# A change to a kernel

A Trainium2 kernel in Tile for eight cores. Each change is traced through the code before it is run; then its result is given, and at the end why.

## The inputs

From the reference program:

~~~python
kernel_name = 'mk_vit_tower_postln_d1_tok_img768_r4_138674'
~~~

The reference program's inputs, by name, type and shape, before any split over the cores:

~~~text
x: bfloat16 [8, 3, 512, 192]
L0_tok_freq_bands: bfloat16 [6]
L0_tok_W: bfloat16 [192, 6912]
L0_attn_w_qkv: bfloat16 [576, 192]
L0_attn_b_qkv: bfloat16 [576]
L0_attn_w_proj: bfloat16 [192, 192]
L0_attn_b_proj: bfloat16 [192]
L0_ffn_gate_w: bfloat16 [8, 192]
L0_ffn_w13: bfloat16 [8, 1024, 192]
L0_ffn_w2: bfloat16 [8, 192, 512]
L0_ffn_norm_w: bfloat16 [8, 192]
~~~

## The kernel

This version passes the check below. Parts that the changes do not touch are left out, as marked.

~~~python
from contextlib import nullcontext
import numpy as np
import concourse.bass as bass
from concourse import mybir
from concourse.kernels.custom_comms.mesh import tile_mesh_allgather_device
dt = mybir.dt
A = mybir.AluOpType
AF = mybir.ActivationFunctionType
AX = mybir.AxisListType
ET = mybir.EngineType
BF, F16, F32, I32 = dt.bfloat16, dt.float16, dt.float32, dt.int32
R8 = ("core_a", "core_b", "hbm")
ALL = [list(range(8))]
CAP = 1280.0
SLOTS = 64
SINSCALE = 6.2831845 / 65536.0
def input_shard_spec():
    return {
        "x": (R8, None, None, None),
        "L0_tok_W": (R8, None),
        "L0_ffn_w13": (R8, None, None),
        "L0_ffn_w2": (R8, None, None),
        "L0_ffn_norm_w": (R8, None),
    }
def kernel(tc, ins, outs):
    nc = tc.nc
    V, S, G, T, Y = nc.vector, nc.scalar, nc.gpsimd, nc.tensor, nc.sync
    out = outs[0]
    with tc.sbuf_pool(name="cst", bufs=1) as cst, tc.sbuf_pool(name="wk", bufs=2) as wk, \
            tc.psum_pool(name="big", bufs=2) as pbig, tc.psum_pool(name="sm", bufs=4) as psm:
        def C(shape, d, name):
            return cst.tile(shape, d, name=name)
        def W(shape, d, name, bufs=2):
            return wk.tile(shape, d, name=name, bufs=bufs)
        def SM(shape, d):
            return psm.tile(shape, d, name="sm")
        def BIG(shape=(128, 2, 512), d=F32):
            return pbig.tile(list(shape), d, name="big")
# ... lines 39 to 45 left out
        S.dma_start(out=w_r[:], in_=ins["L0_tok_W"][:, 6144:6912])
        Y.dma_start(out=x_s[:, 0:2, :], in_=xv[:, 0:2, :])
        S.dma_start(out=fqb[:], in_=ins["L0_tok_freq_bands"][:].partition_broadcast(128))
# ... lines 49 to 55 left out
        G.affine_select(out=idf[:], in_=idf[:], compare_op=A.not_equal, fill=1.0, base=0, pattern=[[-1, 128]], channel_multiplier=1)
# ... lines 57 to 63 left out
        hTa = C([128, 512], F16, "hTa")
        hTb = C([65, 512], F16, "hTb")
        oTa = C([128, 512], F16, "oTa")
        oTb = C([65, 512], F16, "oTb")
# ... lines 68 to 79 left out
        h32 = C([128, 4, 192], F32, "h32")
        wpa = C([128, 192], BF, "wpa")
        wpb = C([65, 192], BF, "wpb")
        PCS = [[0], [1, 2], [3, 4, 5]]
        mine = [C([128, 216 * len(p)], BF, f"wmine{k}") for k, p in enumerate(PCS)]
        ev = [C([128, 8, 216 * len(p)], BF, f"WT{k}") for k, p in enumerate(PCS)]
        WT = [e[:].rearrange("p r (j o) -> p r j o", o=24) for e in ev]
        WI = {i: (k, q) for k, p in enumerate(PCS) for q, i in enumerate(p)}
        dum = C([1, 1], F32, "dum")
        G.memset(dum[:], 0.0)
        deferred = []
        def x_transposes(hf):
            hs = slice(256 * hf, 256 * hf + 256)
            pa = BIG([128, 4, 256], BF)
# ... lines 94 to 101 left out
            if hf == 0:
                S.copy(xT[:, 0:2, hs], pa[:, 0:2, :])
                V.tensor_copy(xT[:, 2:4, hs], pa[:, 2:4, :])
                V.tensor_copy(xT[:, 4, hs], pb[:])
            else:
                deferred.append(lambda: (V.tensor_copy(xT[:, 0:4, hs], pa[:]), V.tensor_copy(xT[:, 4, hs], pb[:])))
        def w_piece(pc):
            ps = SM([128, 9 * len(PCS[pc]), 24], BF)
            for q, i in enumerate(PCS[pc]):
                for s in range(2):
                    T.transpose(ps[:, 9 * q + 4 * s:9 * q + 4 * s + 4, :].rearrange("p j o -> p (j o)"), wv[:, 6 * s + i, :], idb[0:96, 0:96])
            for q, i in enumerate(PCS[pc]):
                for s in range(2):
                    T.transpose(ps[64 * s:64 * s + 64, 9 * q + 8, :], wr[:, 6 * s + i, :], idb[0:24, 0:24])
            if pc == 2:
                return lambda: V.tensor_copy(mine[pc][:], ps[:].rearrange("p j o -> p (j o)"))
            S.copy(mine[pc][:], ps[:].rearrange("p j o -> p (j o)"))
        def phase(hf, i, pool):
            hs = slice(256 * hf, 256 * hf + 256)
            ph = W([128, 9, 256], I32, "ph", 3)
            V.tensor_scalar(ph[:, 0:4, :], xT[:, 0:4, hs], fq[:, i:i + 1], None, A.mult)
            if not pool:
                V.tensor_scalar(ph[:, 4:8, :], xT[:, 0:4, hs], fq[:, i:i + 1], 16384.0, A.mult, A.add)
                V.tensor_scalar(ph[:, 8, :], xT[:, 4, hs], fq[:, i:i + 1], off[:, 0:1], A.mult, A.add)
            else:
                V.tensor_scalar(ph[:, 4:6, :], xT[:, 0:2, hs], fq[:, i:i + 1], 16384.0, A.mult, A.add)
                G.tensor_scalar(ph[:, 6:8, :], xT[:, 2:4, hs], fq[:, i:i + 1], 16384.0, A.mult, A.add)
                G.tensor_scalar(ph[:, 8, :], xT[:, 4, hs], fq[:, i:i + 1], off[:, 0:1], A.mult, A.add)
            return ph
        sins = []
        def sin(c, ph):
            ft = W([128, 9, 256], F16, "ft", 4)
            lo = ph[:].rearrange("p a b -> p (a b)").bitcast(dt.int16).rearrange("p (a b t) -> p a b t", t=2, b=256)[:, :, :, 0]
            if c == 0:
                parts = [(slice(0, 4), slice(0, 256)), (slice(4, 9), slice(0, 256))]
            elif c == 11:
                parts = [(slice(0, 9), slice(0, 128)), (slice(0, 9), slice(128, 256))]
            else:
                parts = [(slice(0, 9), slice(0, 256))]
            for a, b in parts:
                sins.append(S.activation(ft[:, a, b], lo[:, a, b], AF.Sin, scale=SINSCALE).ins)
            return ft
        def tok_mm(acc, i, ft, tts=(0, 1)):
            for tt in tts:
                for j in range(9):
                    T.matmul(acc[:, tt, :], lhsT=ft[:, j, 128 * tt:128 * tt + 128], rhs=WT[WI[i][0]][:, :, 9 * WI[i][1] + j, :],
                             start=(i == 0 and j == 0 and tt == 0), stop=(i == 5 and j == 8), skip_group_check=True)
        hlo = C([128, 4, 192], F16, "hlo")
        h16s = {}
        def h_evac(hf, acc, tts=(0, 1)):
            if hf not in h16s:
                h16s[hf] = W([128, 2, 192], F16, "h16")
            h16 = h16s[hf]
            for tt in tts:
                V.tensor_copy(h16[:, tt, :], acc[:, tt, :])
            return h16
        def h_tr(hf, h16):
            hs = slice(256 * hf, 256 * hf + 256)
            ph = SM([128, 2, 256], F16)
            for tt in range(2):
                T.transpose(ph[:, 0, 128 * tt:128 * tt + 128], h16[:, tt, 0:128], idh[:])
                T.transpose(ph[0:64, 1, 128 * tt:128 * tt + 128], h16[:, tt, 128:192], idh[:])
            return lambda: (V.tensor_copy(hTa[:, hs], ph[:, 0, :]), V.tensor_copy(hTb[0:64, hs], ph[0:64, 1, :]))
        def qk_mm(ps, w, qd, hs):
            hsl = slice(12 * w + 4 * qd, 12 * w + 4 * qd + 4)
            T.matmul(ps, lhsT=qwa[:, hsl, :].rearrange("p a b -> p (a b)"), rhs=hTa[:, hs], start=True, stop=False)
            T.matmul(ps, lhsT=qwb[:, hsl, :].rearrange("p a b -> p (a b)"), rhs=hTb[:, hs], start=False, stop=True)
        def qkv_qk(hf, w, q0, q1):
            hs = slice(256 * hf, 256 * hf + 256)
            ps = SM([128, q1 - q0, 256], F32)
            for qd in range(q0, q1):
                qk_mm(ps[:, qd - q0, :], w, qd, hs)
            def evac():
                if w:
                    V.tensor_copy(qkT[:, 2, q0:q1, hs], ps[:])
                else:
                    for k in range(2):
                        V.tensor_scalar(qkT[:, k, q0:q1, hs], ps[:], em[:, k:k + 1], None, A.mult)
            return evac
        def qkv_v(hf, acc):
            for tt in range(2):
                t = 2 * hf + tt
                ts = slice(128 * t, 128 * t + 128)
                ps = SM([128, 12, 17], F32)
                T.matmul(ps[:], lhsT=hTa[:, ts], rhs=qwa[:, 24:36, 0:17], start=True, stop=False)
                T.matmul(ps[:], lhsT=hTb[:, ts], rhs=qwb[:, 24:36, 0:17], start=False, stop=True)
                V.tensor_copy(Vt[:, t, :, 0:17], ps[:])
            V.tensor_copy(h32[:, 2 * hf:2 * hf + 2, :], acc[:])
            G.tensor_tensor(hlo[:, 2 * hf:2 * hf + 2, :], h32[:, 2 * hf:2 * hf + 2, :], h16s[hf][:], A.subtract)
        def prep_attn():
            pa = SM([128, 36, 16], BF)
            pb = SM([64, 36, 16], BF)
            for j in range(6):
                T.transpose(pa[:, 6 * j:6 * j + 6, :].rearrange("p a b -> p (a b)"), wq_s[:, j, 0:128], idb[0:96, 0:96])
                T.transpose(pb[:, 6 * j:6 * j + 6, :].rearrange("p a b -> p (a b)"), wq_s[:, j, 128:192], idb[0:96, 0:96])
            return lambda: (V.tensor_copy(qwa[:, :, 0:16], pa[:]), V.tensor_copy(qwb[0:64, :, 0:16], pb[:]))
        def prep_proj():
            pa = SM([128, 192], BF)
            pb = SM([64, 192], BF)
            for j in range(2):
                T.transpose(pa[:, 96 * j:96 * j + 96], wp_s[:, j, 0:128], idb[0:96, 0:96])
                T.transpose(pb[:, 96 * j:96 * j + 96], wp_s[:, j, 128:192], idb[0:96, 0:96])
            return lambda: (V.tensor_copy(wpa[:], pa[:]), V.tensor_copy(wpb[0:64, :], pb[:]))
        exps = []
        main = [True]
        groups = [(a, kp, hp) for a in range(2) for kp in range(2) for hp in range(6)]
        Sq, Pq, O = [], [], []
        def attn_s(a, kp, hp):
            qs = slice(256 * a, 256 * a + 256)
            Sx = BIG([128, 2, 2, 256])
            qd, k = hp // 2, hp % 2
            for kk in range(2):
                kt = 2 * kp + kk
                for j in range(2):
                    p0 = 64 * j
                    T.matmul(Sx[:, j, kk, :], lhsT=qkT[p0:p0 + 64, 2, qd, 128 * kt:128 * kt + 128],
                             rhs=qkT[p0:p0 + 64, k, qd, qs], start=True, stop=True, tile_position=(p0, 0))
            return Sx
        def attn_e(Sx):
            P = W([128, 2, 2, 256], BF, "P", 8)
            with tc.issue_after(sins[-1]) if main[0] else nullcontext():
                exps.append(S.activation(P[:].rearrange("p a b c -> p (a b c)"), Sx[:].rearrange("p a b c -> p (a b c)"), AF.Exp, scale=0.25).ins)
            return P
        def new_o():
            return SM([128, 2, 256], F32), SM([128, 256], F32)
        def attn_pv(g):
            a, kp, hp = groups[g]
            qd = hp // 2
            for kk in range(2):
                kt = 2 * kp + kk
                for j in range(4):
                    o = O[a][0][32 * j:32 * j + 32, qd, :] if qd < 2 else O[a][1][32 * j:32 * j + 32, :]
                    T.matmul(o, lhsT=Vt[:, kt, 4 * qd + j, :], rhs=Pq[g + j % 2][:, j // 2, kk, :],
                             start=(kp == 0 and kk == 0 and qd != 1), stop=(kp == 1 and kk == 1), skip_group_check=True, tile_position=(0, 32 * j))
        chunks = [(hf, i) for hf in range(2) for i in range(6)]
        idh = C([128, 128], F16, "idh")
# ... lines 238 to 248 left out
        msk = C([128, 4, 10], BF, "msk")
        def small_loads():
            Y.dma_start(out=qwb[64:65, :, 0:16], in_=ins["L0_attn_b_qkv"][:].rearrange("(a h d) -> a h d", a=1, d=16))
            Y.dma_start(out=wpb[64:65, :], in_=ins["L0_attn_b_proj"][:].unsqueeze(0))
            nwv = ins["L0_ffn_norm_w"][:, :].flatten().unsqueeze(1)
            Y.dma_start(out=g_s[:], in_=ins["L0_ffn_gate_w"][:, :])
            Y.dma_start(out=bp_s[:], in_=ins["L0_attn_b_proj"][:].rearrange("(j p) -> p j", p=96))
            Y.dma_start(out=nwa[:], in_=nwv[0:128, :])
            for k in range(2):
                Y.dma_start(out=nwb[64 * k:64 * k + 64, :], in_=nwv[128:192, :])
        def late_loads(after):
            lds = [Y.dma_start(out=w13_s[:], in_=ins["L0_ffn_w13"][:, :, :].flatten().rearrange("(m p c) -> p m c", m=8, p=128)),
                   Y.dma_start(out=w2_s[:], in_=ins["L0_ffn_w2"][:, :, :].flatten().rearrange("(j p h) -> p j h", p=96, h=512))]
            for ld in lds:
                tc.add_manual_dep(ld.ins, after.name, mybir.DependencyInfo(mybir.DependencyClass.Sync, mybir.DependencyReason.DATA), reason="after the W exchange")
            pid = Y.partition_id()
            tab = np.zeros((8, 8, 8), np.float32)
            for r in range(8):
                tab[r, :r, :] = 1.0
            ltab = nc.inline_tensor(tab.reshape(8, 64))
            Y.dma_start(out=ltm[:].rearrange("p r e -> p (r e)"), in_=ltab[bass.ds(pid, 1), :].partition_broadcast(128).rearrange("p a f -> p (a f)"))
        def late_consts():
            G.memset(ones[:], 1.0)
            G.memset(ut[:], 1.0)
            G.affine_select(out=ut[:], in_=ut[:], compare_op=A.is_gt, fill=0.0, base=0, pattern=[[1, 128]], channel_multiplier=-1)
            G.memset(uti[:], 1.0)
            G.affine_select(out=uti[:], in_=uti[:], compare_op=A.is_ge, fill=0.0, base=0, pattern=[[1, 128]], channel_multiplier=-1)
            G.iota(iota[:], pattern=[[1, SLOTS]], base=1, channel_multiplier=0, allow_small_or_imprecise_dtypes=True)
        EW1 = C([128, 8, 1536], F16, "EW1")
        EW2 = C([128, 8, 768], F16, "EW2")
        def prep_gate():
# ... lines 280 to 285 left out
            G.tensor_copy(wpx[:, :, 192], bp_s[:])
            V.tensor_reduce(gm[:], g_s[:], AX.X, A.add)
            V.tensor_scalar(gm[:], gm[:], 1.0 / 192.0, None, A.mult)
            V.tensor_scalar(gc[:], g_s[:], gm[:, 0:1], None, A.subtract)
            yield
            V.tensor_copy(gs3[:, 0, :], gc[:])
            V.tensor_tensor(gr[:], gc[:], gs3[:, 0, :], A.subtract)
            V.tensor_copy(gs3[:, 1, :], gr[:])
            V.tensor_tensor(gs3[:, 2, :], gr[:], gs3[:, 1, :], A.subtract)
            yield
            pg = SM([128, 2, 8], F32)
            T.transpose(pg[:, 0, :], gc[:, 0:128], idf[0:8, 0:8])
            T.transpose(pg[0:64, 1, :], gc[:, 128:192], idf[0:8, 0:8])
            pj = SM([96, 2, 3, 8], BF)
            for j in range(2):
                for k in range(3):
                    T.transpose(pj[:, j, k, :], gs3[:, k, 96 * j:96 * j + 96], idb[0:8, 0:8])
            yield
            gj = C([96, 2, 24], BF, "gj")
            V.tensor_copy(gj[:], pj[:].rearrange("p j k e -> p j (k e)"))
            V.tensor_copy(gha[:, 0:8], pg[:, 0, :])
            V.tensor_copy(ghb[0:64, 0:8], pg[0:64, 1, :])
            V.tensor_tensor(gha[:, 8:16], pg[:, 0, :], gha[:, 0:8], A.subtract)
            V.tensor_tensor(ghb[0:64, 8:16], pg[0:64, 1, :], ghb[0:64, 0:8], A.subtract)
            yield
            pw = SM([128, 2, 24], F32)
            for j in range(2):
                T.matmul(pw[:, 0, :], lhsT=wpx[:, j, 0:128], rhs=gj[:, j, :], start=(j == 0), stop=(j == 1), skip_group_check=True)
            for j in range(2):
                T.matmul(pw[0:65, 1, :], lhsT=wpx[:, j, 128:193], rhs=gj[:, j, :], start=False, stop=(j == 1), skip_group_check=True)
            yield
            wsum = C([128, 2, 8], F32, "wsum")
            V.tensor_reduce(wsum[:, 0, :], pw[:, 0, :].rearrange("p (k e) -> p e k", e=8), AX.X, A.add)
            V.tensor_reduce(wsum[0:65, 1, :], pw[0:65, 1, :].rearrange("p (k e) -> p e k", e=8), AX.X, A.add)
            V.tensor_copy(wga[:, 0:8], wsum[:, 0, :])
            V.tensor_copy(wgb[:, 0:8], wsum[0:65, 1, :])
            V.tensor_tensor(wga[:, 8:16], wsum[:, 0, :], wga[:, 0:8], A.subtract)
            V.tensor_tensor(wgb[:, 8:16], wsum[0:65, 1, :], wgb[:, 0:8], A.subtract)
        def prep_ffn():
            me = W([128, 2304], F16, "ft", 4)
            ps = SM([128, 8, 128], BF)
            for m in range(8):
                T.transpose(ps[:, m, :], w13_s[:, m, 0:128], idb[:])
            V.tensor_scalar(me[:, 0:1024], ps[:].rearrange("p a b -> p (a b)"), nwa[:, 0:1], None, A.mult)
            yield
            ps = SM([128, 4, 128], BF)
            for m in range(8):
                p0 = 64 * (m // 4)
                T.transpose(ps[p0:p0 + 64, m % 4, :], w13_s[:, m, 128:192], idb[:])
            V.tensor_scalar(me[:, 1024:1536], ps[:].rearrange("p a b -> p (a b)"), nwb[:, 0:1], None, A.mult)
            yield
            ps = SM([128, 4, 192], BF)
            for k in range(4):
                for j in range(2):
                    T.transpose(ps[:, k, 96 * j:96 * j + 96], w2_s[:, j, 128 * k:128 * k + 128], idb[0:96, 0:96])
            V.tensor_copy(me[:, 1536:2304], ps[:].rearrange("p a b -> p (a b)"))
            with tc.collective(replica_groups=ALL, shared_outs=[EW1[:], EW2[:]], sems=2) as cc:
                i1 = cc.remote_dma_broadcast_einops(EW1[:], me[:, 0:1536], remote_sem=cc.sems[0], repeat="R p f -> S p R f")
                i2 = cc.remote_dma_broadcast_einops(EW2[:], me[:, 1536:2304], remote_sem=cc.sems[1], repeat="R p f -> S p R f")
                cc.wait_inc(cc.sems[0], i1, acquire=[EW1[:]])
                cc.wait_inc(cc.sems[1], i2, acquire=[EW2[:]])
            yield
            for hf in range(2):
                yield
                hs = slice(256 * hf, 256 * hf + 256)
                ph = SM([128, 2, 256], F16)
                for tt in range(2):
                    T.transpose(ph[:, 0, 128 * tt:128 * tt + 128], hlo[:, 2 * hf + tt, 0:128], idh[:])
                    T.transpose(ph[0:64, 1, 128 * tt:128 * tt + 128], hlo[:, 2 * hf + tt, 128:192], idh[:])
                V.tensor_copy(hLa[:, hs], ph[:, 0, :])
                V.tensor_copy(hLb[:, hs], ph[0:64, 1, :])
            yield
            V.tensor_reduce(vb[:, 0:1], Vt[:, :, :, 0:16], AX.XYZ, A.max, apply_absolute_value=True)
            V.tensor_scalar(vb[:, 0:1], vb[:, 0:1], 16.0, None, A.is_lt)
        hLa = C([128, 512], F16, "hLa")
        hLb = C([64, 512], F16, "hLb")
        wga = C([128, 16], F16, "wga")
        wgb = C([65, 16], F16, "wgb")
        gha = C([128, 16], F16, "gha")
        ghb = C([65, 16], F16, "ghb")
        vb = C([128, 2], F32, "vb")
        def rsqrt(v, n, name):
            ti = W([128, n], I32, name + "_i")
            y = W([128, n], F32, name + "_y")
            q = W([128, n], F32, name + "_q")
            V.tensor_scalar(ti[:], v.bitcast(I32), 1, None, A.logical_shift_right)
            V.tensor_scalar(y[:].bitcast(I32), ti[:], -1.0, 1597463007.0, A.mult, A.add)
            for _ in range(2):
                V.scalar_tensor_tensor(q[:], y[:], -0.5, y[:], A.mult, A.mult)
                V.tensor_tensor(q[:], q[:], v, A.mult)
                V.scalar_tensor_tensor(y[:], q[:], 1.5, y[:], A.add, A.mult)
            return y
        x1 = C([128, 4, 192], F32, "x1")
        wgt = C([128, 4, 8], F32, "wgt")
        z = C([128, 4, 256], F16, "z")
        zg = W([128, 2, 2, 8, 2 * SLOTS], F16, "ph", 3)
        Pm = W([128, 2, 8, 2 * SLOTS], F16, "ft", 4)
        def post_half(a):
            qs = slice(256 * a, 256 * a + 256)
            tl = slice(2 * a, 2 * a + 2)
            o16 = W([128, 2, 12, 16], F16, "o16")
            rec = W([128, 2, 12], F32, "rec")
            zs = W([128, 2, 12], F32, "zsum")
            oU = W([128, 3, 256], F16, "oU")
            V.tensor_scalar(oU[:, 0:2, :], O[a][0][:], 0.0625, None, A.mult)
            yield
            pt = SM([128, 2, 12, 32], F16)
            def norm(q0, q1):
                hh = slice(4 * q0, 4 * q1)
                for qt in range(2):
                    for qd in range(q0, q1):
                        T.transpose(pt[:, qt, 4 * qd:4 * qd + 4, :].rearrange("p h d -> p (h d)"), oU[:, qd, 128 * qt:128 * qt + 128], idh[:])
                V.tensor_copy(zs[:, :, hh], pt[:, :, hh, 16])
                V.reciprocal(rec[:, :, hh], zs[:, :, hh])
                V.tensor_tensor(o16[:, :, hh, :], pt[:, :, hh, 0:16], rec[:, :, hh].unsqueeze(3).to_broadcast([128, 2, 4 * (q1 - q0), 16]), A.mult)
            norm(0, 2)
            yield
            V.tensor_scalar(oU[:, 2, :], O[a][1][:], 0.0625, None, A.mult)
            yield
            norm(2, 3)
            yield
            po = SM([128, 2, 256], F16)
            for qt in range(2):
                ov = o16[:, qt].rearrange("p h d -> p (h d)")
                T.transpose(po[:, 0, 128 * qt:128 * qt + 128], ov[:, 0:128], idh[:])
                T.transpose(po[0:64, 1, 128 * qt:128 * qt + 128], ov[:, 128:192], idh[:])
            V.tensor_copy(oTa[:, qs], po[:, 0, :])
            V.tensor_copy(oTb[0:64, qs], po[0:64, 1, :])
            yield
            yv = W([128, 2, 192], F32, "yv")
            st = W([128, 2, 6], F32, "st")
            mv = W([128, 2, 2], F32, "mv")
            lr = W([128, 2, 8], F32, "lr")
            m8 = W([128, 2, 8], F32, "m8")
            ps = SM([128, 2, 256], F32)
            for qt in range(2):
                ts = slice(256 * a + 128 * qt, 256 * a + 128 * qt + 128)
                terms = [(oTa, wga, 16), (oTb, wgb, 16), (hTa, gha, 16), (hTb, ghb, 16), (hLa, gha, 8), (hLb, ghb, 8)]
                for k, (l, r, n) in enumerate(terms):
                    T.matmul(ps[:, qt, 192:192 + n], lhsT=l[:, ts], rhs=r[0:l.shape[0], 0:n], start=(qt == 0 and k == 0), stop=(k == 5), skip_group_check=True)
            for qt in range(2):
                ts = slice(256 * a + 128 * qt, 256 * a + 128 * qt + 128)
                T.matmul(ps[:, qt, 0:192], lhsT=oTa[:, ts], rhs=wpa[:], start=False, stop=False, skip_group_check=True)
                T.matmul(ps[:, qt, 0:192], lhsT=oTb[:, ts], rhs=wpb[:], start=False, stop=True, skip_group_check=True)
            V.tensor_reduce(lr[:], ps[:, :, 192:208].rearrange("p q (s e) -> p q e s", e=8), AX.X, A.add)
            for qt in range(2):
                V.max(out=m8[:, qt, :], in_=lr[:, qt, :])
            V.tensor_tensor(msk[:, tl, 0:8], lr[:], m8[:, :, 1:2].to_broadcast([128, 2, 8]), A.is_ge)
            V.tensor_tensor(yv[:], ps[:, :, 0:192], h32[:, tl, :], A.add)
            for qt in range(2):
                V.bn_stats(st[:, qt, :], yv[:, qt, :])
            for qt in range(2):
                V.bn_aggr(mv[:, qt, :], st[:, qt, :])
            yield
            pq = SM([128, 2, 8], F32)
            T.matmul(pq[:], lhsT=uti[:], rhs=msk[:, tl, 0:8], start=True, stop=True)
            sl = W([128, 2, 8], BF, "sl")
            V.tensor_tensor(sl[:], pq[:], msk[:, tl, 0:8], A.mult)
            for qt in range(2):
                V.tensor_tensor(Pm[:, a, :, SLOTS * qt:SLOTS * qt + SLOTS], iota[:].unsqueeze(1).to_broadcast([128, 8, SLOTS]), sl[:, qt, :].unsqueeze(2).to_broadcast([128, 8, SLOTS]), A.is_equal)
            bz = W([128, 4], F32, "bz")
            V.tensor_reduce(bz[:, 0:1], zs[:].rearrange("p a h -> p (a h)"), AX.X, A.max)
            V.tensor_reduce(bz[:, 1:2], zs[:].rearrange("p a h -> p (a h)"), AX.X, A.min)
            V.tensor_reduce(bz[:, 2:3], sl[:].rearrange("p a e -> p (a e)"), AX.X, A.max)
            V.tensor_scalar(bz[:, 0:1], bz[:, 0:1], 3750.0, None, A.is_lt)
            V.tensor_scalar(bz[:, 1:2], bz[:, 1:2], 0.0625, None, A.is_gt)
            V.tensor_scalar(msk[:, 2 * a, 9:10], bz[:, 2:3], float(SLOTS) + 0.5, None, A.is_lt)
            V.tensor_tensor(bz[:, 0:1], bz[:, 0:1], bz[:, 1:2], A.mult)
            V.tensor_tensor(msk[:, 2 * a, 8:9], bz[:, 0:1], vb[:, 0:1], A.mult)
            ve = W([128, 2, 2], F32, "ve")
            V.tensor_scalar(ve[:, 0, :], mv[:, :, 1], 1e-5, None, A.add)
            V.tensor_scalar(ve[:, 1, :], mv[:, :, 1], 1.0 + 0.25e-6, 0.25e-11, A.mult, A.add)
            rs = rsqrt(ve[:].rearrange("p a b -> p (a b)"), 4, "r1")
            for qt in range(2):
                t = 2 * a + qt
                V.tensor_scalar(z[:, t, 0:192], yv[:, qt, :], mv[:, qt, 0:1], rs[:, 2 + qt:3 + qt], A.subtract, A.mult)
                V.tensor_copy(z[:, t, 192:256], z[:, t, 128:192])
            for qt in range(2):
                t = 2 * a + qt
                G.tensor_scalar(x1[:, t, :], yv[:, qt, :], mv[:, qt, 0:1], rs[:, qt:qt + 1], A.subtract, A.mult)
            yield
            for qt in range(2):
                t = 2 * a + qt
                for k in range(2):
                    pg = SM([128, 8, SLOTS], F32)
                    T.matmul(pg[:], lhsT=z[:, t, 128 * k:128 * k + 128], rhs=Pm[:, a, :, SLOTS * qt:SLOTS * qt + SLOTS], start=True, stop=True)
                    if k == 0:
                        V.tensor_copy(zg[:, a, k, :, SLOTS * qt:SLOTS * qt + SLOTS], pg[:])
                    else:
                        S.copy(zg[:, a, k, :, SLOTS * qt:SLOTS * qt + SLOTS], pg[:])
                yield
            mid = W([128, 2], F32, "mid")
            V.tensor_tensor(mid[:], m8[:, :, 0], m8[:, :, 1], A.add)
            dl = W([128, 2, 8], F32, "dl")
            V.scalar_tensor_tensor(dl[:], mid[:].unsqueeze(2).to_broadcast([128, 2, 8]), -0.5, lr[:], A.mult, A.add)
            for qt in range(2):
                S.activation(dl[:, qt, :], dl[:, qt, :], AF.Tanh, scale=rs[:, qt:qt + 1])
            V.scalar_tensor_tensor(wgt[:, tl, :], dl[:], 1.0, msk[:, tl, 0:8], A.add, A.mult)
        cw = C([128, 4, 8], F32, "cw")
        pos = C([128, 4, 8], F32, "pos")
        bs = C([128, 8, 8], F32, "bs")
        base = C([128, 8], F32, "base")
        cwb = C([128, 4, 8], F16, "cwb")
        cnt = C([128, 10], F32, "cnt")
        fl = C([1, 2], F32, "fl")
        fli = C([1, 2], I32, "fli")
        sc1 = C([128, 4], F32, "sc1")
        allc = C([128, 8, 10], F32, "allc")
        Pw = W([128, 2, 8, 2 * SLOTS], F16, "ft", 4)
        def counts():
            pc = SM([128, 10], F32)
            for t in range(4):
                T.matmul(pc[:], lhsT=ones[:], rhs=msk[:, t, :], start=(t == 0), stop=(t == 3))
            V.tensor_copy(cnt[:], pc[:])
            tile_mesh_allgather_device(tc, allc[:], cnt[:], "R p f -> S p R f", replica_groups=ALL)
        def route():
            pp = SM([128, 8], F32)
            for t in range(4):
                T.matmul(pp[:], lhsT=ut[:], rhs=msk[:, t, 0:8], start=(t == 0), stop=(t == 3))
            V.tensor_copy(pos[:, 0, :], pp[:])
            for t in range(3):
                V.tensor_tensor(pos[:, t + 1, :], pos[:, t, :], msk[:, t, 0:8], A.add)
            yield
            if main[0]:
                V.tensor_reduce(fl[:], allc[0:1, :, 8:10].rearrange("p r e -> p e r"), AX.X, A.min)
                V.tensor_copy(fli[:], fl[:])
            V.tensor_tensor(bs[:], allc[:, :, 0:8], ltm[:], A.mult)
            V.tensor_reduce(base[:], bs[:].rearrange("p r e -> p e r"), AX.X, A.add)
            V.tensor_scalar(base[:], base[:], -1.0, CAP, A.mult, A.add)
            V.tensor_tensor(pos[:], pos[:], base[:].unsqueeze(1).to_broadcast([128, 4, 8]), A.is_lt)
            V.scalar_tensor_tensor(cw[:], pos[:], 0.5, wgt[:], A.mult, A.mult)
            V.tensor_reduce(sc1[:], cw[:], AX.X, A.add)
            V.tensor_scalar(sc1[:], sc1[:], 1.0, None, A.add)
            V.tensor_copy(cwb[:], cw[:])
            for t in range(4):
                if t % 2 == 0:
                    yield
                c = slice(SLOTS * (t % 2), SLOTS * (t % 2) + SLOTS)
                V.tensor_tensor(Pw[:, t // 2, :, c], Pm[:, t // 2, :, c], cwb[:, t, :].unsqueeze(2).to_broadcast([128, 8, SLOTS]), A.mult)
        ys = W([128, 2, 8, 192], F16, "wsag", 1)
        GU, HID = {}, {}
        def moe_up(a, e):
            wa = EW1[:, e, 0:1024].rearrange("p (m h) -> p m h", h=128)
            wb = EW1[:, e, 1024:1536].rearrange("p (m h) -> p m h", h=128)
            gu = BIG([128, 2, 4, 128])
            for j in range(4):
                for w in range(2):
                    T.matmul(gu[:, w, j, :], lhsT=wa[:, 4 * w + j, :], rhs=zg[:, a, 0, e, :], start=(j == 0), stop=False, skip_group_check=True)
            for j in range(4):
                for w in range(2):
                    T.matmul(gu[:, w, j, :], lhsT=wb[64 * w:64 * w + 64, j, :], rhs=zg[64 * w:64 * w + 64, a, 1, e, :], start=False, stop=True, skip_group_check=True)
            sg = W([128, 4, 128], F16, "sg", 3)
            with tc.issue_after(exps[-1]):
                S.activation(sg[:], gu[:, 0], AF.Silu)
            hid = W([128, 4, 128], F16, "hid", 3)
            V.tensor_tensor(hid[:], gu[:, 1], sg[:], A.mult)
            HID[a, e] = hid
        def moe_down(a, e):
            w2 = EW2[:, e, :].rearrange("p (k d) -> p k d", d=192)
            py = SM([128, 192], F32)
            for k in range(4):
                T.matmul(py[:], lhsT=HID[a, e][:, k, :], rhs=w2[:, k, :], start=(k == 0), stop=(k == 3))
            S.copy(ys[:, a, e, :], py[:])
        yo = W([128, 4, 192], F32, "wy", 1)
        PTs = {}
        def scat_prep(a):
            pt = SM([128, 8, 128], F16)
            for e in range(8):
                T.transpose(pt[:, e, :], Pw[:, a, e, :], idh[:])
            PTs[a] = W([128, 8, 128], F16, "PT")
            V.tensor_copy(PTs[a][:], pt[:])
        def final(a, dense=False):
            PT = None if dense else PTs[a]
            acc = [] if dense else [SM([128, 192], F32), SM([128, 192], F32)]
            for e in range(0 if dense else 8):
                for tt in range(2):
                    T.matmul(acc[tt][:], lhsT=PT[64 * tt:64 * tt + 64, e, :], rhs=ys[64 * tt:64 * tt + 64, a, e, :],
                             start=(e == 0), stop=(e == 7), skip_group_check=True)
            st = W([128, 2, 6], F32, "fst")
            mv = W([128, 2, 2], F32, "fmv")
            for tt in range(2):
                t = 2 * a + tt
                if not dense:
                    V.scalar_tensor_tensor(yo[:, t, :], x1[:, t, :], sc1[:, t:t + 1], acc[tt][:], A.mult, A.add)
            for tt in range(2):
                t = 2 * a + tt
                V.bn_stats(st[:, tt, :], yo[:, t, :])
            for tt in range(2):
                V.bn_aggr(mv[:, tt, :], st[:, tt, :])
            yield
            ve = W([128, 2], F32, "fve")
            V.tensor_scalar(ve[:], mv[:, :, 1], 1e-5, None, A.add)
            rs = rsqrt(ve[:], 2, "rf")
            ob = W([128, 384], BF, "ob")
            for tt in range(2):
                t = 2 * a + tt
                V.tensor_scalar(ob[:, 192 * tt:192 * tt + 192], yo[:, t, :], mv[:, tt, 0:1], rs[:, tt:tt + 1], A.subtract, A.mult)
            ag = W([128, 8, 384], BF, "ph", 3)
            tile_mesh_allgather_device(tc, ag[:], ob[:], "R p f -> S p R f", replica_groups=ALL)
            ov = out[:, :, :].rearrange("r (p t) c -> p r (t c)", t=4)
            Y.dma_start(out=ov[:, :, 384 * a:384 * a + 384], in_=ag[:])
        def run(gen, n=1):
            for _ in range(n):
                next(gen, None)
        with tc.manual_schedule(engines={ET.PE, ET.DVE, ET.Activation, ET.Pool}):
# ... lines 591 to 618 left out
            def tok_step(c):
# ... lines 620 to 663 left out
                if c == 6:
                    dl_["hq"] = h_tr(0, dl_["h16"])
                    run(pgt)
                if c == 7:
                    dl_["k01"] = qkv_qk(0, 1, 0, 2)
                    dl_["q01"] = qkv_qk(0, 0, 0, 2)
                    late_consts()
                if c == 9:
                    for g in range(2):
                        Sq.append(attn_s(*groups[g]))
                if c == 10:
                    dl_["k2"] = qkv_qk(0, 1, 2, 3)
                    dl_["q2"] = qkv_qk(0, 0, 2, 3)
            with tc.collective(replica_groups=ALL, shared_outs=[e[:] for e in ev], sems=3) as cc:
                def send(k):
                    return cc.remote_dma_broadcast_einops(ev[k][:], mine[k][:], remote_sem=cc.sems[k], repeat="R p f -> S p R f")
                def recv(k, inc):
                    cc.wait_inc(cc.sems[k], inc, acquire=[ev[k][:]])
# ... lines 682 to 689 left out
            h16 = h_evac(1, accs[1], (1,))
            def grp(g):
                Sq.append(attn_s(*groups[g]))
                Pq.append(attn_e(Sq[g]))
            grp(3)
            h_tr(1, h16)()
            grp(4)
            ke = qkv_qk(1, 1, 0, 2)
            grp(5)
            ke()
            qkv_v(0, accs[0])
            grp(6)
            qkv_qk(1, 1, 2, 3)()
            qkv_v(1, accs[1])
            grp(7)
            O.append(new_o())
            attn_pv(0)
        pf, p0, p1 = prep_ffn(), post_half(0), post_half(1)
        after0 = {11: 1, 12: 1, 13: 1, 15: 1, 17: 1, 18: 1, 20: 1}
        for g in range(8, 24):
            Sq.append(attn_s(*groups[g]))
            Pq.append(attn_e(Sq[g]))
            if g < 10:
                qkv_qk(1, 0, 0 if g == 8 else 2, 2 if g == 8 else 3)()
            if g == 8:
                attn_pv(2)
            if g == 9:
                attn_pv(4)
            if g % 2 == 1:
                attn_pv(g - 3)
            run(p0, after0.get(g, 0))
            if 8 <= g < 18:
                run(pf)
            if g == 13:
                O.append(new_o())
            if g == 23:
                run(p1)
        attn_pv(22)
        run(p0)
        run(p1)
        run(p0)
        run(p1)
        for e in range(8):
            moe_up(0, e)
            run(p1, {0: 1, 1: 1, 2: 1, 3: 1, 6: 1, 7: 1}.get(e, 0))
            if e == 0:
                run(p0)
            if e == 3:
                counts()
                rt = route()
                run(rt)
            if e > 0:
                moe_down(0, e - 1)
        moe_down(0, 7)
        run(p1, 20)
        f0 = final(0)
        for e in range(8):
            moe_up(1, e)
            if e > 0:
                moe_down(1, e - 1)
            run(rt)
            if e == 2:
                scat_prep(0)
            if e in (4, 5):
                run(f0)
        moe_down(1, 7)
        run(f0, 9)
        scat_prep(1)
        f1 = final(1)
        run(f1, 9)
        def row_max(t):
            ts = slice(128 * t, 128 * t + 128)
            mx = W([128, 12], F32, "rec")
            nm = W([128, 12, 32], F16, "o16")
            V.memset(nm[:], 0.0)
            for hp in range(6):
                qd, k = hp // 2, hp % 2
                Sx = BIG([128, 2, 512])
                for j in range(2):
                    p0 = 64 * j
                    T.matmul(Sx[:, j, :], lhsT=qkT[p0:p0 + 64, k, qd, ts], rhs=qkT[p0:p0 + 64, 2, qd, :], start=True, stop=True, tile_position=(p0, 0))
                V.tensor_reduce(mx[:].rearrange("p (q j k) -> p q j k", j=2, k=2)[:, qd, :, k], Sx[:], AX.X, A.max)
            V.tensor_scalar(nm[:, :, 16], mx[:], -1.0 / 64.0, None, A.mult)
            pn = SM([128, 3, 128], F16)
            for qd in range(3):
                T.transpose(pn[:, qd, :], nm[:, 4 * qd:4 * qd + 4, :].rearrange("p h d -> p (h d)"), idh[:])
            for k in range(2):
                V.scalar_tensor_tensor(qkT[:, k, :, ts], pn[:], em[:, k:k + 1], qkT[:, k, :, ts], A.mult, A.add)
        def moe_dense():
            zT = W([128, 2, 512], F16, "P", 8)
            for t in range(4):
                pz = SM([128, 2, 128], F16)
                for k in range(2):
                    T.transpose(pz[:, k, :], z[:, t, 128 * k:128 * k + 128], idh[:])
                V.tensor_copy(zT[:, :, 128 * t:128 * t + 128], pz[:])
            for t in range(4):
                V.tensor_scalar(yo[:, t, :], x1[:, t, :], sc1[:, t:t + 1], None, A.mult)
            for e in range(8):
                wa = EW1[:, e, 0:1024].rearrange("p (m h) -> p m h", h=128)
# ... lines 789 to 829 left out
~~~

## The check

Each version is built for the chip and then run in the instruction-level simulator with its race detector on. The run must end, and the outputs must be finite and agree with the reference within bounds. A version can fail by a data race, a semaphore race, a deadlock, NaN or inf, wrong values, a read of memory that it has not written, or a refusal by the build. The simulator fills memory that was never written with NaN and refuses most reads of bytes that still belong to an earlier tile. Tile gives a tile its slot at its first write; tiles of one tag take their slots in the order in which the code first writes them, while other ready work may be reordered; a deadlock over slots is found when the kernel is built. The race detector takes semaphore waits and drains, with what follows from them, as order. Queue order serves between TensorE's matmuls and transposes, except in the row-tile case below; on another engine it does not order a compute instruction's write after an earlier compute instruction's read, whatever the distance. It also counts as data races, when nothing orders them, two engines on one PSUM bank and 32-partition quadrant, reads included; two matmuls from different row tiles of one tiling mode into one bank and quadrant; and two Pool instructions in which different Q7 cores both read or both write the same 16 partitions, the cores being counted from each operand's start partition. A wait on an engine's compute instruction covers its earlier compute instructions. Most reads of SBUF or PSUM bytes last written under another tensor's name are refused, padding included.

## Change 1, to the kernel above

~~~diff
--- before.py
+++ after.py
@@ -146,7 +146,6 @@
                 for j in range(9):
                     T.matmul(acc[:, tt, :], lhsT=ft[:, j, 128 * tt:128 * tt + 128], rhs=WT[WI[i][0]][:, :, 9 * WI[i][1] + j, :],
                              start=(i == 0 and j == 0 and tt == 0), stop=(i == 5 and j == 8), skip_group_check=True)
-        hlo = C([128, 4, 192], F16, "hlo")
         h16s = {}
         def h_evac(hf, acc, tts=(0, 1)):
             if hf not in h16s:
@@ -160,6 +159,7 @@
             ph = SM([128, 2, 256], F16)
             for tt in range(2):
                 T.transpose(ph[:, 0, 128 * tt:128 * tt + 128], h16[:, tt, 0:128], idh[:])
+            for tt in range(2):
                 T.transpose(ph[0:64, 1, 128 * tt:128 * tt + 128], h16[:, tt, 128:192], idh[:])
             return lambda: (V.tensor_copy(hTa[:, hs], ph[:, 0, :]), V.tensor_copy(hTb[0:64, hs], ph[0:64, 1, :]))
         def qk_mm(ps, w, qd, hs):
@@ -187,7 +187,6 @@
                 T.matmul(ps[:], lhsT=hTb[:, ts], rhs=qwb[:, 24:36, 0:17], start=False, stop=True)
                 V.tensor_copy(Vt[:, t, :, 0:17], ps[:])
             V.tensor_copy(h32[:, 2 * hf:2 * hf + 2, :], acc[:])
-            G.tensor_tensor(hlo[:, 2 * hf:2 * hf + 2, :], h32[:, 2 * hf:2 * hf + 2, :], h16s[hf][:], A.subtract)
         def prep_attn():
             pa = SM([128, 36, 16], BF)
             pb = SM([64, 36, 16], BF)
@@ -326,39 +325,30 @@
             ps = SM([128, 8, 128], BF)
             for m in range(8):
                 T.transpose(ps[:, m, :], w13_s[:, m, 0:128], idb[:])
+            yield
             V.tensor_scalar(me[:, 0:1024], ps[:].rearrange("p a b -> p (a b)"), nwa[:, 0:1], None, A.mult)
             yield
             ps = SM([128, 4, 128], BF)
             for m in range(8):
                 p0 = 64 * (m // 4)
                 T.transpose(ps[p0:p0 + 64, m % 4, :], w13_s[:, m, 128:192], idb[:])
+            yield
             V.tensor_scalar(me[:, 1024:1536], ps[:].rearrange("p a b -> p (a b)"), nwb[:, 0:1], None, A.mult)
             yield
             ps = SM([128, 4, 192], BF)
             for k in range(4):
                 for j in range(2):
                     T.transpose(ps[:, k, 96 * j:96 * j + 96], w2_s[:, j, 128 * k:128 * k + 128], idb[0:96, 0:96])
+            yield
             V.tensor_copy(me[:, 1536:2304], ps[:].rearrange("p a b -> p (a b)"))
             with tc.collective(replica_groups=ALL, shared_outs=[EW1[:], EW2[:]], sems=2) as cc:
                 i1 = cc.remote_dma_broadcast_einops(EW1[:], me[:, 0:1536], remote_sem=cc.sems[0], repeat="R p f -> S p R f")
                 i2 = cc.remote_dma_broadcast_einops(EW2[:], me[:, 1536:2304], remote_sem=cc.sems[1], repeat="R p f -> S p R f")
                 cc.wait_inc(cc.sems[0], i1, acquire=[EW1[:]])
                 cc.wait_inc(cc.sems[1], i2, acquire=[EW2[:]])
-            yield
-            for hf in range(2):
-                yield
-                hs = slice(256 * hf, 256 * hf + 256)
-                ph = SM([128, 2, 256], F16)
-                for tt in range(2):
-                    T.transpose(ph[:, 0, 128 * tt:128 * tt + 128], hlo[:, 2 * hf + tt, 0:128], idh[:])
-                    T.transpose(ph[0:64, 1, 128 * tt:128 * tt + 128], hlo[:, 2 * hf + tt, 128:192], idh[:])
-                V.tensor_copy(hLa[:, hs], ph[:, 0, :])
-                V.tensor_copy(hLb[:, hs], ph[0:64, 1, :])
-            yield
+        def v_bound():
             V.tensor_reduce(vb[:, 0:1], Vt[:, :, :, 0:16], AX.XYZ, A.max, apply_absolute_value=True)
             V.tensor_scalar(vb[:, 0:1], vb[:, 0:1], 16.0, None, A.is_lt)
-        hLa = C([128, 512], F16, "hLa")
-        hLb = C([64, 512], F16, "hLb")
         wga = C([128, 16], F16, "wga")
         wgb = C([65, 16], F16, "wgb")
         gha = C([128, 16], F16, "gha")
@@ -390,25 +380,31 @@
             V.tensor_scalar(oU[:, 0:2, :], O[a][0][:], 0.0625, None, A.mult)
             yield
             pt = SM([128, 2, 12, 32], F16)
-            def norm(q0, q1):
-                hh = slice(4 * q0, 4 * q1)
+            def norm_tr(q0, q1):
                 for qt in range(2):
                     for qd in range(q0, q1):
                         T.transpose(pt[:, qt, 4 * qd:4 * qd + 4, :].rearrange("p h d -> p (h d)"), oU[:, qd, 128 * qt:128 * qt + 128], idh[:])
+            def norm(q0, q1):
+                hh = slice(4 * q0, 4 * q1)
                 V.tensor_copy(zs[:, :, hh], pt[:, :, hh, 16])
                 V.reciprocal(rec[:, :, hh], zs[:, :, hh])
                 V.tensor_tensor(o16[:, :, hh, :], pt[:, :, hh, 0:16], rec[:, :, hh].unsqueeze(3).to_broadcast([128, 2, 4 * (q1 - q0), 16]), A.mult)
+            norm_tr(0, 2)
+            yield
             norm(0, 2)
-            yield
             V.tensor_scalar(oU[:, 2, :], O[a][1][:], 0.0625, None, A.mult)
             yield
+            norm_tr(2, 3)
+            yield
             norm(2, 3)
             yield
             po = SM([128, 2, 256], F16)
-            for qt in range(2):
-                ov = o16[:, qt].rearrange("p h d -> p (h d)")
-                T.transpose(po[:, 0, 128 * qt:128 * qt + 128], ov[:, 0:128], idh[:])
-                T.transpose(po[0:64, 1, 128 * qt:128 * qt + 128], ov[:, 128:192], idh[:])
+            ov = o16[:].rearrange("p t h d -> p t (h d)")
+            for qt in range(2):
+                T.transpose(po[:, 0, 128 * qt:128 * qt + 128], ov[:, qt, 0:128], idh[:])
+            for qt in range(2):
+                T.transpose(po[0:64, 1, 128 * qt:128 * qt + 128], ov[:, qt, 128:192], idh[:])
+            yield
             V.tensor_copy(oTa[:, qs], po[:, 0, :])
             V.tensor_copy(oTb[0:64, qs], po[0:64, 1, :])
             yield
@@ -420,13 +416,14 @@
             ps = SM([128, 2, 256], F32)
             for qt in range(2):
                 ts = slice(256 * a + 128 * qt, 256 * a + 128 * qt + 128)
-                terms = [(oTa, wga, 16), (oTb, wgb, 16), (hTa, gha, 16), (hTb, ghb, 16), (hLa, gha, 8), (hLb, ghb, 8)]
+                terms = [(oTa, wga, 16), (oTb, wgb, 16), (hTa, gha, 16), (hTb, ghb, 16)]
                 for k, (l, r, n) in enumerate(terms):
-                    T.matmul(ps[:, qt, 192:192 + n], lhsT=l[:, ts], rhs=r[0:l.shape[0], 0:n], start=(qt == 0 and k == 0), stop=(k == 5), skip_group_check=True)
+                    T.matmul(ps[:, qt, 192:192 + n], lhsT=l[:, ts], rhs=r[0:l.shape[0], 0:n], start=(qt == 0 and k == 0), stop=(k == 3), skip_group_check=True)
             for qt in range(2):
                 ts = slice(256 * a + 128 * qt, 256 * a + 128 * qt + 128)
                 T.matmul(ps[:, qt, 0:192], lhsT=oTa[:, ts], rhs=wpa[:], start=False, stop=False, skip_group_check=True)
                 T.matmul(ps[:, qt, 0:192], lhsT=oTb[:, ts], rhs=wpb[:], start=False, stop=True, skip_group_check=True)
+            yield
             V.tensor_reduce(lr[:], ps[:, :, 192:208].rearrange("p q (s e) -> p q e s", e=8), AX.X, A.add)
             for qt in range(2):
                 V.max(out=m8[:, qt, :], in_=lr[:, qt, :])
@@ -439,10 +436,41 @@
             yield
             pq = SM([128, 2, 8], F32)
             T.matmul(pq[:], lhsT=uti[:], rhs=msk[:, tl, 0:8], start=True, stop=True)
+            yield
             sl = W([128, 2, 8], BF, "sl")
             V.tensor_tensor(sl[:], pq[:], msk[:, tl, 0:8], A.mult)
             for qt in range(2):
                 V.tensor_tensor(Pm[:, a, :, SLOTS * qt:SLOTS * qt + SLOTS], iota[:].unsqueeze(1).to_broadcast([128, 8, SLOTS]), sl[:, qt, :].unsqueeze(2).to_broadcast([128, 8, SLOTS]), A.is_equal)
+            ve = W([128, 2, 2], F32, "ve")
+            V.tensor_scalar(ve[:, 0, :], mv[:, :, 1], 1e-5, None, A.add)
+            V.tensor_scalar(ve[:, 1, :], mv[:, :, 1], 1.0 + 0.25e-6, 0.25e-11, A.mult, A.add)
+            rs = rsqrt(ve[:].rearrange("p a b -> p (a b)"), 4, "r1")
+            for qt in range(2):
+                t = 2 * a + qt
+                V.tensor_scalar(z[:, t, 0:192], yv[:, qt, :], mv[:, qt, 0:1], rs[:, 2 + qt:3 + qt], A.subtract, A.mult)
+                V.tensor_copy(z[:, t, 192:256], z[:, t, 128:192])
+            for qt in range(2):
+                t = 2 * a + qt
+                G.tensor_scalar(x1[:, t, :], yv[:, qt, :], mv[:, qt, 0:1], rs[:, qt:qt + 1], A.subtract, A.mult)
+            yield
+            for qt in range(2):
+                t = 2 * a + qt
+                pgs = []
+                for k in range(2):
+                    pg = SM([128, 8, SLOTS], F32)
+                    T.matmul(pg[:], lhsT=z[:, t, 128 * k:128 * k + 128], rhs=Pm[:, a, :, SLOTS * qt:SLOTS * qt + SLOTS], start=True, stop=True)
+                    pgs.append(pg)
+                yield
+                V.tensor_copy(zg[:, a, 0, :, SLOTS * qt:SLOTS * qt + SLOTS], pgs[0][:])
+                S.copy(zg[:, a, 1, :, SLOTS * qt:SLOTS * qt + SLOTS], pgs[1][:])
+                yield
+            mid = W([128, 2], F32, "mid")
+            V.tensor_tensor(mid[:], m8[:, :, 0], m8[:, :, 1], A.add)
+            dl = W([128, 2, 8], F32, "dl")
+            V.scalar_tensor_tensor(dl[:], mid[:].unsqueeze(2).to_broadcast([128, 2, 8]), -0.5, lr[:], A.mult, A.add)
+            for qt in range(2):
+                S.activation(dl[:, qt, :], dl[:, qt, :], AF.Tanh, scale=rs[:, qt:qt + 1])
+            V.scalar_tensor_tensor(wgt[:, tl, :], dl[:], 1.0, msk[:, tl, 0:8], A.add, A.mult)
             bz = W([128, 4], F32, "bz")
             V.tensor_reduce(bz[:, 0:1], zs[:].rearrange("p a h -> p (a h)"), AX.X, A.max)
             V.tensor_reduce(bz[:, 1:2], zs[:].rearrange("p a h -> p (a h)"), AX.X, A.min)
@@ -452,35 +480,6 @@
             V.tensor_scalar(msk[:, 2 * a, 9:10], bz[:, 2:3], float(SLOTS) + 0.5, None, A.is_lt)
             V.tensor_tensor(bz[:, 0:1], bz[:, 0:1], bz[:, 1:2], A.mult)
             V.tensor_tensor(msk[:, 2 * a, 8:9], bz[:, 0:1], vb[:, 0:1], A.mult)
-            ve = W([128, 2, 2], F32, "ve")
-            V.tensor_scalar(ve[:, 0, :], mv[:, :, 1], 1e-5, None, A.add)
-            V.tensor_scalar(ve[:, 1, :], mv[:, :, 1], 1.0 + 0.25e-6, 0.25e-11, A.mult, A.add)
-            rs = rsqrt(ve[:].rearrange("p a b -> p (a b)"), 4, "r1")
-            for qt in range(2):
-                t = 2 * a + qt
-                V.tensor_scalar(z[:, t, 0:192], yv[:, qt, :], mv[:, qt, 0:1], rs[:, 2 + qt:3 + qt], A.subtract, A.mult)
-                V.tensor_copy(z[:, t, 192:256], z[:, t, 128:192])
-            for qt in range(2):
-                t = 2 * a + qt
-                G.tensor_scalar(x1[:, t, :], yv[:, qt, :], mv[:, qt, 0:1], rs[:, qt:qt + 1], A.subtract, A.mult)
-            yield
-            for qt in range(2):
-                t = 2 * a + qt
-                for k in range(2):
-                    pg = SM([128, 8, SLOTS], F32)
-                    T.matmul(pg[:], lhsT=z[:, t, 128 * k:128 * k + 128], rhs=Pm[:, a, :, SLOTS * qt:SLOTS * qt + SLOTS], start=True, stop=True)
-                    if k == 0:
-                        V.tensor_copy(zg[:, a, k, :, SLOTS * qt:SLOTS * qt + SLOTS], pg[:])
-                    else:
-                        S.copy(zg[:, a, k, :, SLOTS * qt:SLOTS * qt + SLOTS], pg[:])
-                yield
-            mid = W([128, 2], F32, "mid")
-            V.tensor_tensor(mid[:], m8[:, :, 0], m8[:, :, 1], A.add)
-            dl = W([128, 2, 8], F32, "dl")
-            V.scalar_tensor_tensor(dl[:], mid[:].unsqueeze(2).to_broadcast([128, 2, 8]), -0.5, lr[:], A.mult, A.add)
-            for qt in range(2):
-                S.activation(dl[:, qt, :], dl[:, qt, :], AF.Tanh, scale=rs[:, qt:qt + 1])
-            V.scalar_tensor_tensor(wgt[:, tl, :], dl[:], 1.0, msk[:, tl, 0:8], A.add, A.mult)
         cw = C([128, 4, 8], F32, "cw")
         pos = C([128, 4, 8], F32, "pos")
         bs = C([128, 8, 8], F32, "bs")
@@ -704,44 +703,55 @@
             grp(7)
             O.append(new_o())
             attn_pv(0)
-        pf, p0, p1 = prep_ffn(), post_half(0), post_half(1)
-        after0 = {11: 1, 12: 1, 13: 1, 15: 1, 17: 1, 18: 1, 20: 1}
-        for g in range(8, 24):
-            Sq.append(attn_s(*groups[g]))
-            Pq.append(attn_e(Sq[g]))
-            if g < 10:
-                qkv_qk(1, 0, 0 if g == 8 else 2, 2 if g == 8 else 3)()
-            if g == 8:
-                attn_pv(2)
-            if g == 9:
-                attn_pv(4)
-            if g % 2 == 1:
-                attn_pv(g - 3)
-            run(p0, after0.get(g, 0))
-            if 8 <= g < 18:
-                run(pf)
-            if g == 13:
-                O.append(new_o())
-            if g == 23:
-                run(p1)
-        attn_pv(22)
-        run(p0)
-        run(p1)
-        run(p0)
-        run(p1)
+            pf, p0, p1 = prep_ffn(), post_half(0), post_half(1)
+            qe = []
+            def q_pe(q0, q1):
+                qe.append(qkv_qk(1, 0, q0, q1))
+            def q_dve():
+                qe.pop()()
+            pv = {9: 2, 11: 4, 12: 6, 13: 8, 14: 10, 15: 12, 17: 14, 19: 16, 21: 18, 22: 20}
+            extra = {
+                8: [lambda: run(pf)],
+                9: [lambda: run(pf), lambda: q_pe(0, 2)],
+                10: [q_dve, lambda: run(pf)],
+                11: [lambda: run(pf), lambda: run(pf)],
+                12: [lambda: run(pf), lambda: q_pe(2, 3)],
+                13: [q_dve],
+                14: [lambda: run(p0)],
+                15: [lambda: run(p0)],
+                16: [lambda: run(p0)],
+                17: [lambda: run(p0)],
+                18: [lambda: run(p0), lambda: run(p0)],
+                19: [lambda: run(p0), lambda: run(p0)],
+                20: [lambda: run(p0), lambda: run(p0)],
+                21: [lambda: run(p0)],
+                22: [lambda: run(p0)],
+                23: [lambda: run(p0), lambda: run(p1)],
+            }
+            for g in range(8, 24):
+                grp(g)
+                if g == 15:
+                    O.append(new_o())
+                if g in pv:
+                    attn_pv(pv[g])
+                for f in extra[g]:
+                    f()
+            attn_pv(22)
+        run(p0, 2)
         for e in range(8):
             moe_up(0, e)
-            run(p1, {0: 1, 1: 1, 2: 1, 3: 1, 6: 1, 7: 1}.get(e, 0))
+            run(p1, 2)
             if e == 0:
                 run(p0)
-            if e == 3:
+                v_bound()
+            if e == 7:
+                run(p1, 20)
                 counts()
                 rt = route()
                 run(rt)
             if e > 0:
                 moe_down(0, e - 1)
         moe_down(0, 7)
-        run(p1, 20)
         f0 = final(0)
         for e in range(8):
             moe_up(1, e)
~~~

### Trace

1. The diff's hunks in order.
 - `hlo` goes: the constant tile and its `G.tensor_tensor` write.
 - `h_tr` splits one transpose loop into two; same PSUM tile, tag "sm".
 - `prep_ffn` gains a `yield` between each set of transposes and its evacuation; the `hLa`/`hLb` stages go; the `vb` pair becomes a function `v_bound`.
 - `post_half`: `norm` splits into `norm_tr` and `norm`, with more yields; the two `hLa` terms go (`stop=(k == 3)`); both `pg` tiles of a `qt` are now live together; the `bz` block moves to the generator's end.
 - The driver: the g = 8..23 loop moves under `tc.manual_schedule`, with tables `pv` and `extra`; `v_bound()` is called at e == 0; `counts()` moves to e == 7.

2. `h_tr`: the same four transposes into the same bytes, none accumulating. The evacuation lambda follows all four. Nothing changes.

3. Removed `hlo`, `hLa`, `hLb`: the printed readers were the two terms `(hLa, gha, 8), (hLb, ghb, 8)` and the transposes in `prep_ffn`; all are deleted. moe_dense is partly left out, so its names cannot be checked there. The chain in `ps[:, qt, 192:208]` now has k = 0..3, `start` only at qt == 0, k == 0, so the bank's bits are cleared once. Numerically the logits lose the fp16 residue of h; that can move a top-2 choice only for a near tie, and its size cannot be settled from the text.

4. Do the "sm" slots, four banks, hold along the new order? `O[0][0]` is written at `attn_pv(0)`, slot 1.
 g=8: `pf` run 1 writes one tile. g=9: run 2 evacuates it, then `q_pe(0, 2)` writes another. g=10: `q_dve` evacuates it, and run 3 writes the second weight tile. g=11: `attn_pv(4)` is the first write of `O[0][1]`, run 4 evacuates, run 5 writes the third tile: live are both O tiles and that one. g=12: run 6 evacuates, then `q_pe(2, 3)`. g=13: `q_dve`.
 g=14: p0 run 1 reads `O[0][0]`, complete since `attn_pv(8)` at g=13. g=15: `attn_pv(12)` first writes `O[1][0]`; `pt` follows: three live. g=16 releases `O[0][1]`. g=18: `pt` is read out and `po` written. g=19: `attn_pv(16)` first writes `O[1][1]`; `po` is read out, `ps` written.
 g=22: two `pg` tiles beside `O[1][0]` and `O[1][1]`: exactly four. Their copies come at g=23. Each time the releasing evacuation is issued before the next first write, so no cycle forms.

5. "P" has 8 slots. `grp(g)` needs tile g-8 freed. g=10 needs P2, read by `attn_pv(2)` at g=9; g=12 needs P4, read at g=11; g=16 needs P8, read at g=13; g=22 needs P14, read at g=17. All readers are issued earlier.

6. Query readiness: `grp(12)` reads `qkT` for qd 0, second half of the tokens, evacuated at g=10. `grp(16)` has hp = 4, qd = 2, evacuated at g=13. `attn_pv(22)` reads P22 and P23, after `grp(23)`. p1's first run at g=23 reads `O[1][0]`, whose last writes are `attn_pv(18)` and `attn_pv(20)`, at g=21 and g=22. Good.

7. `vb`: who writes it before its reader? The printed writers are the two lines now in `v_bound`; the tile is `vb = C([128, 2], F32, "vb")` with bufs 1. The reader is `V.tensor_tensor(msk[:, 2 * a, 8:9], bz[:, 0:1], vb[:, 0:1], A.mult)`, now in the last section of `post_half`.
 p0's resumptions: 14, 15, 16, 17 give runs 1 to 4; g=18 gives 5, 6; g=19 gives 7, 8; g=20 gives 9, 10; g=21 is 11; g=22 is 12; g=23 is 13.
 Matched to sections: 1 oU; 2 norm_tr(0,2); 3 norm and oU[2]; 4 norm_tr(2,3); 5 norm(2,3); 6 po; 7 oTa/oTb; 8 logit matmuls; 9 lr to bn_aggr; 10 pq; 11 sl to x1; 12 qt0 matmuls; 13 qt0 copies. `run(p0, 2)` then gives 14, the qt1 matmuls, and 15, the qt1 copies.
 Run 16 is the rest: mid, dl, wgt, bz, and the read of `vb`.

8. Where does run 16 fall? The code is `if e == 0:` then `run(p0)` then `v_bound()`. So the program traces the read of `vb[:, 0:1]` first and its first write second. In the earlier code `prep_ffn` wrote `vb` during the g loop (ten resumptions, g=8 to g=17), while the reading section ran later, so the order was right there. Now it is inverted.

9. Could the order be saved by something else? No printed line outside `v_bound` writes `vb`, and `v_bound()` is called once. Tile derives dependencies from traced order, so the later `tensor_reduce` would be a write after a read and could not be moved ahead of it. A fresh constant tile has no earlier writer. The tok_step lines are left out and not judged.

10. Consequence: the multiply takes 128 partitions of a tile that has no write at that point, hence no slot or bytes of its own. Were the bytes to be read, they would be NaN, go to `msk[:, 0, 8]`, and through `ones` into `cnt[:, 8]`; the flag would be poisoned. The read itself comes before any of this.

11. The rest, briefly. p1 at e = 0..7 takes runs 2 to 17, at e == 7 finished before `counts()`; its own read of `vb` comes after `v_bound`. `route()` follows `counts()`, and `rt` is used in the e loop of `moe_up(1, e)` only after creation. The moe loop's "sm" use peaks at e=5 with two `pg` and one `py`, within four. `wgt` and `cw` are written before `route` reads them.

12. Weighing: slots, P tiles and query order all hold; the dropped residue is a possible small value change met only at the end. The certain fault on every schedule is step 8: `vb` is read by p0's last section before `v_bound` writes it. The forecast is a refusal as a read of never written memory; NaN in the flag is the next candidate.

Verdict before the run: it reads memory that it has not written, or goes out of bounds (chance of passing: 4 in 100).

### Result

The version read memory that it had not written, or went out of bounds.

~~~text
concourse.bass_interp.WorkerFailure: Worker process crashed during simulation: 1 (exit code 1), 2 (exit code 1), 3 (exit code 1), 4 (exit code 1), 5 (exit code 1), 6 (exit code 1), 7 (exit code 1), 8 (exit code 1)
Worker 1 raised RuntimeError: Attempt to read data for sbuf tensor vb_179 (id: 55) accessed memory that's uninitialized
(The other workers' errors are in this exception's `raised`, and on stderr.)
~~~

## Trying a fix

Step 8 found this fault: `vb_179` is the tile `vb`. At `e == 0` the sixteenth resumption, `run(p0)`, reads `vb[:, 0:1]` for `msk[:, 0, 8:9]`, one call before `v_bound()` first writes it. A repair must trace `v_bound()` first; all of its `Vt` input exists by then.

~~~diff
--- before.py
+++ after.py
@@ -743,6 +743,6 @@
             run(p1, 2)
             if e == 0:
+                v_bound()
                 run(p0)
-                v_bound()
             if e == 7:
                 run(p1, 20)
~~~

With `v_bound()` traced first, Tile makes the multiply of `post_half(0)` wait for both writes of `vb`, and `post_half(1)` reads it at `e == 7`. No tile or PSUM slot is added, so the slot count stands as built. The remaining risk is what the early stop hid: the gate logits without the fp16 residue of h may move a near tie, or the longer `tc.manual_schedule` block may hold a race. A pass is more likely than not. Chance of passing: 77 in 100.

The patched version passed the check.

The pass confirms that tracing `v_bound()` before `run(p0)` cures the fault, since both calls still run and only their order changed; the patched version was not run on a chip. The race feared for the longer `tc.manual_schedule` block did not show, and the logits without the residue stayed within the bounds on the check's inputs. No part of the change is given up. Placing `v_bound()` anywhere between `qkv_v(1, accs[1])` and that `run(p0)` would also keep the order.

## Why change 1 failed

The rule comes from the check: a version can fail by a read of memory that it has not written, as by VectorE's read of `vb` here. Tile orders accesses as the code traces them, so a later write cannot supply an earlier read. Before the change `prep_ffn` wrote `vb` at g=14 and p0 read it at g=20.

A chip would be harmed: leftover SBUF bytes would enter `msk[:, 0, 8]`, hence `cnt` and `fl`. What then uses the flag is left out.

The trace in hindsight. Step 8 decided it, resting on the sixteen sections recounted in step 7.

Step 10 is false in "hence no slot or bytes of its own": the message names an sbuf tensor whose memory was uninitialized, so the build succeeded and the tile had an address.

The result confirms that no left-out line wrote `vb` first, the doubt in step 9.

The possible value change in step 3, dropping the `hLa` and `hLb` terms, also stands in the patched version, which passed the check. Step 3's remark on moe_dense rested on left-out lines. Two counts are of calls and not of sections: step 8's "ten resumptions" are ten calls, of which the seventh, at g=14, already ended `prep_ffn`, and the run 17 of step 11 finds p1 ended by run 16. Neither changes the verdict. Step 11's peak is also loose: e == 6 repeats e == 5, and at both the `pg` copies are traced before `py` is first written; the bound of four holds.

To carry over. When a producer is moved out of a generator into its own call, count the consumer generator's resumptions up to each call site and check that the producer's call is traced before the resumption that reads its tile.
